# A change to a kernel

A Trainium2 kernel in Tile for eight cores. Each change is traced through the code before it is run; then its result is given, and at the end why.

## The inputs

From the reference program:

~~~python
kernel_name = 'mk_seq_postln_d2_jaxref_r8_e5665c'
~~~

The reference program's inputs, by name, type and shape, before any split over the cores:

~~~text
L0_attn_x: bfloat16 [8, 256, 128]
L0_attn_Wq: bfloat16 [128, 1024]
L0_attn_Wkv: bfloat16 [128, 512]
L0_attn_Wo: bfloat16 [1024, 128]
L0_attn_bo: bfloat16 [128]
L0_ffn_weight: bfloat16 [128, 128]
L0_ffn_bias: bfloat16 [128]
L1_attn_w_in_local: bfloat16 [384, 128]
L1_attn_b_in_local: bfloat16 [384]
L1_attn_w_out_local: bfloat16 [128, 128]
L1_attn_b_out_local: bfloat16 [128]
L1_attn_w_in_global: bfloat16 [384, 128]
L1_attn_b_in_global: bfloat16 [384]
L1_attn_w_out_global: bfloat16 [128, 128]
L1_attn_b_out_global: bfloat16 [128]
L1_ffn_Wr: bfloat16 [128, 8]
L1_ffn_br: bfloat16 [8]
L1_ffn_W1: bfloat16 [8, 128, 256]
L1_ffn_b1: bfloat16 [8, 256]
L1_ffn_W2: bfloat16 [8, 256, 128]
L1_ffn_b2: bfloat16 [8, 128]
~~~

## The kernel

This version passes the check below. Lines that stand in the diff are not repeated here, as marked.

~~~python
from concourse import mybir
# ... lines 2 to 13 stand in the diff
    p = np.arange(128)
    tok = np.arange(256)
    inv = 1.0 / 10000.0 ** (np.arange(0, 64, 2, dtype=np.float32) / np.float32(64))
    ang = (tok[None, :].astype(np.float32) * inv[p % 32][:, None].astype(np.float32)).astype(np.float64)
    cs = np.concatenate([np.cos(ang), np.sin(ang)], 1)
    ident = np.eye(128)
    seg = np.zeros((128, 8))
    for t in range(2):
# ... lines 22 to 54 stand in the diff
            return ps.tile([128, 512 if dt == F32 else 1024], dt, name=name, tag="m", bufs=2)
        def psS(name):
            return ps.tile([128, 1024], F32, name=name, tag="S", bufs=2)
        def psO(name):
            return ps.tile([128, 1024], F32, name=name, tag="O", bufs=1)
# ... lines 60 to 275 stand in the diff
                T.matmul(pl[:, c * 128:(c + 1) * 128], wlT[:, c], x2T[t][:], start=(c == 0), stop=False)
            for c in range(2):
                T.matmul(pl[:, c * 128:(c + 1) * 128], bqm[:, c], e0, start=False, stop=False)
# ... lines 279 to 288 stand in the diff
                bank = (pa if r < 2 else pb)[:, (r % 2) * 512:(r % 2) * 512 + 128]
                for s in range(2):
                    T.matmul(bank[s * 64:(s + 1) * 64], qk[r * 32:(r + 1) * 32, 2, s * 64:(s + 1) * 64],
                             qk[r * 32:(r + 1) * 32, 0:2, s * 64:(s + 1) * 64], start=True, stop=True,
# ... lines 293 to 321 stand in the diff
            T.matmul(pg[:, 0:4], bq[:, 0:128], e0[:, 0:4], start=False, stop=False)
            T.matmul(pg[:, 4:8], wgT[:, 1], mT[:], start=False, stop=False)
# ... lines 324 to 423 stand in the diff
~~~

## The check

Each version is built for the chip and then run in the instruction-level simulator with its race detector on. The run must end, and the outputs must be finite and agree with the reference within bounds. A version can fail by a data race, a semaphore race, a deadlock, NaN or inf, wrong values, a read of memory that it has not written, or a refusal by the build. The simulator fills memory that was never written with NaN and refuses most reads of bytes that still belong to an earlier tile. Tile gives a tile its slot at its first write; tiles of one tag take their slots in the order in which the code first writes them, while other ready work may be reordered; a deadlock over slots is found when the kernel is built. The race detector takes semaphore waits and drains, with what follows from them, as order. Queue order serves between TensorE's matmuls and transposes, except in the row-tile case below; on another engine it does not order a compute instruction's write after an earlier compute instruction's read, whatever the distance. It also counts as data races, when nothing orders them, two engines on one PSUM bank and 32-partition quadrant, reads included; two matmuls from different row tiles of one tiling mode into one bank and quadrant; and two Pool instructions in which different Q7 cores both read or both write the same 16 partitions, the cores being counted from each operand's start partition. A wait on an engine's compute instruction covers its earlier compute instructions. Most reads of SBUF or PSUM bytes last written under another tensor's name are refused, padding included.

## Change 1, to the kernel above

~~~diff
--- before.py
+++ after.py
@@ -2,12 +2,14 @@
 import concourse.bass as bass
 import numpy as np
 import ml_dtypes
+from concourse.replica_groups import logical_to_physical_core_id, CoreAddress, get_dma_mask_from_physical
 F32 = mybir.dt.float32
 F16 = mybir.dt.float16
 BF = mybir.dt.bfloat16
 A = mybir.AluOpType
 AF = mybir.ActivationFunctionType
 AX = mybir.AxisListType
+ET = mybir.EngineType
 def input_shard_spec():
     return {"L0_attn_x": (("core_a", "core_b", "hbm"), None, None)}
 def _consts():
@@ -22,33 +24,32 @@
         for s in range(2):
             seg[s * 64:(s + 1) * 64, t * 4 + t * 2 + s] = 1.0 / 64
     onehot = np.zeros((128, 256))
+    gmask = np.zeros((128, 4))
+    nmask = np.zeros((128, 128))
     for h in range(4):
+        gmask[h * 32:(h + 1) * 32, h] = 1.0
+        nmask[h * 4:(h + 1) * 4, h * 32:(h + 1) * 32] = 1.0
         for i in range(4):
             onehot[h * 4 + i, i * 64:(i + 1) * 64] = 1.0
-    gmask = np.zeros((128, 4))
-    for h in range(4):
-        gmask[h * 32:(h + 1) * 32, h] = 1.0
-    nmask = np.zeros((128, 128))
-    for h in range(4):
-        nmask[h * 4:(h + 1) * 4, h * 32:(h + 1) * 32] = 1.0
-    f16 = np.concatenate([cs, ident, seg, onehot, gmask, nmask], 1).astype(np.float16)
     e0 = np.zeros((128, 128))
     e0[0:2] = 1.0
+    f16 = np.concatenate([ident, seg, onehot, gmask, nmask], 1).astype(np.float16)
     cmask = np.zeros((128, 2, 128))
     cmask[:, 0, :] = ((np.arange(128) // 16) % 2 == 0)[None, :]
     cmask[:, 1, :] = ((np.arange(128) // 16) % 2 == 1)[None, :]
     bf = np.concatenate([ident, e0, cmask.reshape(128, 256)], 1).astype(ml_dtypes.bfloat16)
-    blk = np.zeros((8, 8, 256))
-    for e in range(8):
-        blk[e, e] = -1e30
-    return f16, bf, blk.reshape(8, 2048).astype(ml_dtypes.bfloat16)
+    blk = np.zeros((128, 2, 256))
+    for b in range(4):
+        for el in range(2):
+            blk[32 * b + 2 * b + el, el] = -1e30
+    return cs.astype(np.float16), f16, bf, blk.reshape(128, 512).astype(ml_dtypes.bfloat16)
 def kernel(tc, ins, outs):
     nc = tc.nc
     V, S, G, T, D = nc.vector, nc.scalar, nc.gpsimd, nc.tensor, nc.sync
-    cf, cb, cblk = _consts()
+    ccs, cf, cb, cblk = _consts()
+    d_cs = nc.inline_tensor(ccs, "ccs")
     d_cf, d_cb, d_blk = nc.inline_tensor(cf, "cf16"), nc.inline_tensor(cb, "cbf"), nc.inline_tensor(cblk, "cblk")
     with tc.sbuf_pool(name="sb", bufs=1) as sb, tc.sbuf_pool(name="wk", bufs=2) as wk, tc.psum_pool(name="ps", bufs=2) as ps:
-        S.preload_act_table_set("natural_log_exp_and_others")
         def st(shape, dt, name):
             return sb.tile(shape, dt, name=name)
         def pm(name, dt=F32):
@@ -60,216 +61,279 @@
         x = st([128, 2, 128], BF, "x")
         wkv = st([128, 512], BF, "wkv")
         wq = st([128, 1024], BF, "wq")
+        cst = st([128, 512], F16, "cst")
         kf = st([128, cf.shape[1]], F16, "kf")
         kb = st([128, cb.shape[1]], BF, "kb")
         wo = st([128, 8, 128], BF, "wo")
         wf = st([128, 128], BF, "wf")
         wl = st([128, 3, 128], BF, "wl")
         wg = st([128, 3, 128], BF, "wg")
-        wol = st([128, 128], BF, "wol")
-        wog = st([128, 128], BF, "wog")
+        wol = st([128, 2, 128], BF, "wol")
         wr = st([128, 8], BF, "wr")
         w1 = st([128, 8, 256], BF, "w1")
         w2 = st([128, 8, 2, 128], BF, "w2")
-        brow = st([128, 128 * 9], BF, "brow")
-        bm = st([128, 8, 256], BF, "bm")
+        brow = st([128, 1544], BF, "brow")
+        bm = st([128, 512], BF, "bm")
         b2 = st([128, 128], BF, "b2")
-        V.memset(brow[:], 0.0)
-        G.memset(bm[:], 0.0)
-        G.memset(b2[:], 0.0)
+        fb = st([128, 128], BF, "fb")
         D.dma_start(out=x[:], in_=ins["L0_attn_x"][0].rearrange("(t p) d -> p t d", p=128))
         D.dma_start(out=kb[:], in_=d_cb[:, :])
         D.dma_start(out=wkv[:], in_=ins["L0_attn_Wkv"][:, :])
-        D.dma_start(out=wq[:], in_=ins["L0_attn_Wq"][:, :])
+        D.dma_start(out=cst[:], in_=d_cs[:, :])
+        S.dma_start(out=wq[:], in_=ins["L0_attn_Wq"][:, :])
+        S.preload_act_table_set("natural_log_exp_and_others")
+        D.dma_start(out=wf[:], in_=ins["L0_ffn_weight"][:, :])
         D.dma_start(out=kf[:], in_=d_cf[:, :])
-        D.dma_start(out=wo[:], in_=ins["L0_attn_Wo"].rearrange("(p c) d -> p c d", c=8))
-        D.dma_start(out=wf[:], in_=ins["L0_ffn_weight"][:, :])
+        D.dma_start(out=wo[:], in_=ins["L0_attn_Wo"].rearrange("(c p) d -> p c d", p=128))
         D.dma_start(out=wl[:], in_=ins["L1_attn_w_in_local"].rearrange("(c p) k -> p c k", p=128))
         D.dma_start(out=wg[:], in_=ins["L1_attn_w_in_global"].rearrange("(c p) k -> p c k", p=128))
-        D.dma_start(out=wol[:], in_=ins["L1_attn_w_out_local"][:, :])
-        D.dma_start(out=wog[:], in_=ins["L1_attn_w_out_global"][:, :])
+        D.dma_start(out=wol[:, 0], in_=ins["L1_attn_w_out_local"][:, :])
+        D.dma_start(out=wol[:, 1], in_=ins["L1_attn_w_out_global"][:, :])
         D.dma_start(out=w1[:], in_=ins["L1_ffn_W1"].rearrange("e d h -> d e h"))
         D.dma_start(out=w2[:], in_=ins["L1_ffn_W2"].rearrange("e (p c) d -> p e c d", c=2))
-        BO, BFF, BQL, BVL, BOL, BQG, BR = 0, 128, 256, 512, 640, 768, 1024 + 128
-        brow2 = st([128, 384 + 8], BF, "brow2")
-        V.memset(brow2[:], 0.0)
-        def row(dst, name, lo, hi):
-            G.dma_start(out=dst, in_=ins[name][lo:hi].unsqueeze(0))
-        row(brow[0:1, 0:128], "L0_attn_bo", 0, 128)
-        row(brow[0:1, 128:256], "L0_ffn_bias", 0, 128)
-        row(brow[0:1, 256:384], "L1_attn_b_in_local", 0, 128)
-        row(brow[0:1, 384:512], "L1_attn_b_in_local", 0, 128)
-        row(brow[0:1, 512:640], "L1_attn_b_in_local", 256, 384)
-        row(brow[0:1, 640:768], "L1_attn_b_out_local", 0, 128)
-        row(brow[1:2, 640:768], "L1_attn_b_out_global", 0, 128)
-        row(brow[0:1, 768:1152], "L1_attn_b_in_global", 0, 384)
-        row(brow2[0:1, 0:8], "L1_ffn_br", 0, 8)
+        G.memset(brow[:], 0.0)
+        G.memset(b2[:], 0.0)
+        def row(lo, n, name, src=0, p=0):
+            G.dma_start(out=brow[p:p + 1, lo:lo + n], in_=ins[name][src:src + n].unsqueeze(0))
+        BO, BQL, BVL, BOL, BQG, BR = 0, 128, 384, 512, 640, 1024
+        row(BO, 128, "L0_attn_bo")
+        row(BQL, 128, "L1_attn_b_in_local")
+        row(BQL + 128, 128, "L1_attn_b_in_local")
+        row(BVL, 128, "L1_attn_b_in_local", 256)
+        row(BOL, 128, "L1_attn_b_out_local")
+        row(BOL, 128, "L1_attn_b_out_global", 0, 1)
+        row(BQG, 384, "L1_attn_b_in_global")
+        row(BR, 8, "L1_ffn_br")
+        G.dma_start(out=fb[:], in_=ins["L0_ffn_bias"][:].unsqueeze(0).broadcast_to([128, 128]))
         G.dma_start(out=wr[:], in_=ins["L1_ffn_Wr"][:, :])
-        G.dma_start(out=bm[0:8], in_=d_blk[:, :].rearrange("e (f h) -> e f h", f=8))
-        G.dma_start(out=bm[32:40], in_=ins["L1_ffn_b1"][:, :].unsqueeze(1).broadcast_to([8, 8, 256]))
-        G.dma_start(out=b2[32:40, :], in_=ins["L1_ffn_b2"][:, :])
-        cs = kf[:, 0:512].rearrange("p (c i) -> p c i", c=2)
-        idh = kf[:, 512:640]
-        segm = kf[:, 640:648]
-        oneh = kf[:, 648:904]
-        gmask = kf[:, 904:908]
-        nmask = kf[:, 908:1036]
+        D.dma_start(out=bm[:], in_=d_blk[:, :])
+        for e in range(8):
+            r = 34 * (e // 2) + 8 + e % 2
+            G.dma_start(out=bm[r:r + 1, (e % 2) * 256:(e % 2) * 256 + 256], in_=ins["L1_ffn_b1"][e:e + 1, :])
+        G.dma_start(out=b2[8:16, :], in_=ins["L1_ffn_b2"][:, :])
+        cs = cst[:].rearrange("p (c i) -> p c i", c=2)
+        idh = kf[:, 0:128]
+        segm = kf[:, 128:136]
+        oneh = kf[:, 136:392]
+        gmask = kf[:, 392:396]
+        nmask = kf[:, 396:524]
         idb = kb[:, 0:128]
         e0 = kb[:, 128:256]
         cmask = kb[:, 256:512].rearrange("p (a f) -> p a f", a=2)
-        wkr = st([128, 4, 64], BF, "wkr")
-        wk4 = wkv[:, 0:256].rearrange("p (g f) -> p g f", g=4)
-        G.tensor_scalar(wkr[:, :, 0:32], wk4[:, :, 32:64], -1.0, None, A.mult)
-        G.tensor_copy(wkr[:, :, 32:64], wk4[:, :, 0:32])
         xT = st([128, 256], BF, "xT")
         pxT = pm("pxT", BF)
         for t in range(2):
             T.transpose(pxT[:, t * 128:(t + 1) * 128], x[:, t, :], idb)
         V.tensor_copy(xT[:], pxT[:, 0:256])
-        kt = st([128, 2, 2, 256], F16, "kt")
-        for P in range(2):
-            pk = pm("pk")
-            T.matmul(pk[:, 0:256], wkv[:, P * 128:(P + 1) * 128], xT[:], start=True, stop=False)
-            T.matmul(pk[:, 256:512], wkr[:].rearrange("p g f -> p (g f)")[:, P * 128:(P + 1) * 128], xT[:], start=False, stop=True)
-            t1 = wk.tile([128, 2, 256], F16, name="t1")
-            t2 = wk.tile([128, 2, 256], F16, name="t2")
-            V.tensor_tensor(t1[:], pk[:, 0:256].unsqueeze(1).broadcast_to([128, 2, 256]), cs, A.mult)
-            V.tensor_tensor(t2[:], pk[:, 256:512].unsqueeze(1).broadcast_to([128, 2, 256]), cs, A.mult)
-            V.tensor_tensor(kt[:, P, 0], t1[:, 0], t2[:, 1], A.add)
-            V.tensor_tensor(kt[:, P, 1], t1[:, 1], t2[:, 0], A.subtract)
+        wkr = st([128, 4, 64], BF, "wkr")
+        wk4 = wkv[:, 0:256].rearrange("p (g f) -> p g f", g=4)
+        V.tensor_scalar(wkr[:, :, 0:32], wk4[:, :, 32:64], -1.0, None, A.mult)
+        V.tensor_copy(wkr[:, :, 32:64], wk4[:, :, 0:32])
         wqp = st([128, 2, 4, 2, 64], BF, "wqp")
         for P in range(2):
             V.tensor_copy(wqp[:, P], wq[:, P * 512:(P + 1) * 512].rearrange("p (a m d) -> p m a d", a=2, m=4))
+        kt = st([128, 2, 2, 256], F16, "kt")
         va = st([128, 2, 4, 65], F16, "va")
         G.memset(va[:, :, :, 64:65], 1.0)
+        vl = [st([128, 8, 17], F16, "vl%d" % t) for t in range(2)]
+        vg = st([4, 129], F16, "vg")
+        RMs = [st([128, 4, 32], F16, "RM%d" % t) for t in range(2)]
+        for t in range(2):
+            G.memset(vl[t][:, :, 16:17], 1.0)
+            G.memset(RMs[t][:], 0.0)
+        G.memset(vg[:, 128:129], 1.0)
+        qcs = {}
+        def q_mm(dst, t, P):
+            for m in range(4):
+                T.matmul(dst[:, m * 128:(m + 1) * 128], wqp[:, P, m].rearrange("p a d -> p (a d)"), xT[:, t * 128:(t + 1) * 128], start=(m == 0), stop=(m == 3))
+        def q_evac(src, t, P, eng):
+            q16 = wk.tile([128, 4, 128], F16, name="q16")
+            S.activation(q16[:], src.rearrange("p (m i) -> p m i", m=4), AF.Copy)
+            qc = st([128, 2, 4, 128], F16, "qcs%d%d" % (t, P))
+            for c in range(2):
+                eng.tensor_tensor(qc[:, c], q16[:], cs[:, c, t * 128:(t + 1) * 128].unsqueeze(1).broadcast_to([128, 4, 128]), A.mult)
+            qcs[t, P] = qc
+        def k_evac(src, P):
+            k16 = wk.tile([128, 2, 256], F16, name="k16")
+            S.activation(k16[:].rearrange("p a i -> p (a i)"), src, AF.Copy)
+            t1 = wk.tile([128, 2, 256], F16, name="t1")
+            t2 = wk.tile([128, 2, 256], F16, name="t2")
+            V.tensor_tensor(t1[:], k16[:, 0].unsqueeze(1).broadcast_to([128, 2, 256]), cs, A.mult)
+            V.tensor_tensor(t2[:], k16[:, 1].unsqueeze(1).broadcast_to([128, 2, 256]), cs, A.mult)
+            V.tensor_tensor(kt[:, P, 0], t1[:, 0], t2[:, 1], A.add)
+            V.tensor_tensor(kt[:, P, 1], t1[:, 1], t2[:, 0], A.subtract)
+        pK = psS("pK")
+        pQ = psS("pQ")
+        for P in range(2):
+            T.matmul(pK[:, P * 512:P * 512 + 256], wkv[:, P * 128:(P + 1) * 128], xT[:], start=True, stop=False)
+            T.matmul(pK[:, P * 512 + 256:P * 512 + 512], wkr[:].rearrange("p g f -> p (g f)")[:, P * 128:(P + 1) * 128], xT[:], start=False, stop=True)
+            k_evac(pK[:, P * 512:P * 512 + 512], P)
+            q_mm(pQ[:, P * 512:(P + 1) * 512], 0, P)
+            q_evac(pQ[:, P * 512:(P + 1) * 512], 0, P, V)
+        pv = psO("pv")
         for j in range(2):
-            pv = pm("pv")
-            T.matmul(pv[:, 0:256], xT[:, j * 128:(j + 1) * 128], wkv[:, 256:512], start=True, stop=True)
-            S.activation(va[:, j, :, 0:64], pv[:, 0:256].rearrange("p (g f) -> p g f", g=4), AF.Copy)
-        def transp_w(dst, src, n, name):
-            pw = pm(name, BF)
-            for c in range(n):
-                T.transpose(pw[:, c * 128:(c + 1) * 128], src[:, c, :], idb)
-            V.tensor_copy(dst, pw[:, 0:n * 128].rearrange("p (c k) -> p c k", c=n))
+            T.matmul(pv[:, j * 512:j * 512 + 256], xT[:, j * 128:(j + 1) * 128], wkv[:, 256:512], start=True, stop=True)
+        S.activation(va[:, :, :, 0:64], pv[:].rearrange("p (j f) -> p j f", j=2)[:, :, 0:256].rearrange("p j (g f) -> p j g f", g=4), AF.Copy)
+        O = [st([128, 16, 64], F16, "O%d" % t) for t in range(2)]
+        OT = [st([128, 8, 128], F16, "OT%d" % t) for t in range(2)]
+        Pt, pos = {}, {}
+        def s_exp(t, P, j):
+            pS = psS("pS")
+            qc = qcs[t, P]
+            for c in range(2):
+                for a in range(2):
+                    T.matmul(pS[:, a * 512:(a + 1) * 512], kt[a * 64:(a + 1) * 64, P, c, j * 128:(j + 1) * 128],
+                             qc[a * 64:(a + 1) * 64, c].rearrange("p m i -> p (m i)"), start=(c == 0), stop=(c == 1))
+            pp = wk.tile([128, 2, 4, 128], F16, name="pp%d" % j)
+            S.activation(pp[:].rearrange("p a m i -> p (a m i)"), pS[:], AF.Exp, scale=0.125, bias=-4.0)
+            Pt[t, P, j] = pp
+        def pvm(t, P, j):
+            if j == 0:
+                pos[t, P] = psO("po")
+            po = pos[t, P]
+            for a in range(2):
+                for m in range(4):
+                    o = po[:, a * 512 + m * 65:a * 512 + m * 65 + 65]
+                    T.matmul(o, Pt[t, P, j][:, a, m, :], va[:, j, 2 * P + a, :], start=(m == 0 and j == 0), stop=(m == 3 and j == 1))
+        def norm(t, P):
+            po4 = pos[t, P][:].rearrange("p (a f) -> p a f", a=2)[:, :, 0:260].rearrange("p a (m f) -> p a m f", m=4)
+            rl = wk.tile([128, 2, 4], F32, name="rl")
+            V.reciprocal(rl[:], po4[:, :, :, 64])
+            V.tensor_tensor(O[t][:, 8 * P:8 * P + 8].rearrange("p (a m) f -> p a m f", a=2), po4[:, :, :, 0:64], rl[:].unsqueeze(3).broadcast_to([128, 2, 4, 64]), A.mult)
+        def otr(t, P, eng):
+            pT = pm("pOT", F16)
+            Of = O[t][:].rearrange("p h d -> p (h d)")
+            for c in range(4):
+                T.transpose(pT[:, c * 128:(c + 1) * 128], Of[:, (4 * P + c) * 128:(4 * P + c + 1) * 128], idh)
+            d = OT[t][:, 4 * P:4 * P + 4].rearrange("p c i -> p (c i)")
+            if eng is V:
+                V.tensor_copy(d, pT[:, 0:512])
+            else:
+                S.activation(d, pT[:, 0:512], AF.Copy)
         def quant(dst, xx, tg):
             x3 = xx.rearrange("p (b k) -> p b k", b=4)
             am = wk.tile([128, 4], F32, name="am" + tg)
             V.tensor_reduce(am[:], x3, AX.X, A.max, apply_absolute_value=True)
+            yield
             sc = wk.tile([128, 4], F32, name="sc" + tg)
             V.tensor_scalar(sc[:], am[:], 1.0 / 7.5, 1e-30, A.mult, A.max)
+            yield
             rs = wk.tile([128, 4], F32, name="rs" + tg)
             V.reciprocal(rs[:], sc[:])
+            yield
             xs = wk.tile([128, 4, 32], F32, name="xs" + tg)
             V.tensor_tensor(xs[:], x3, rs[:].unsqueeze(2).broadcast_to([128, 4, 32]), A.mult)
+            yield
             M = wk.tile([128, 4, 32], F32, name="M" + tg)
             V.scalar_tensor_tensor(M[:], xs[:], -1.0, xs[:], A.mult, A.max)
+            yield
             V.tensor_scalar(M[:], M[:], float(1 + 2.0 ** -17), float(2.0 ** 20), A.max, A.mult)
+            yield
             V.tensor_tensor(xs[:], xs[:], M[:], A.add)
+            yield
             V.tensor_tensor(xs[:], xs[:], M[:], A.subtract)
+            yield
             V.tensor_tensor(dst.rearrange("p (b k) -> p b k", b=4), xs[:], sc[:].unsqueeze(2).broadcast_to([128, 4, 32]), A.mult)
         wd = st([128, 128], F16, "wd")
-        quant(wd[:], wf[:], "w")
         wdT = st([128, 128], F16, "wdT")
-        pwd = pm("pwd", F16)
-        T.transpose(pwd[:, 0:128], wd[:], idh)
-        V.tensor_copy(wdT[:], pwd[:, 0:128])
         wlT = st([128, 4, 128], BF, "wlT")
-        pw = pm("pwl", BF)
-        for c in range(3):
-            T.transpose(pw[:, c * 128:(c + 1) * 128], wl[:, c, :], idb)
-        V.tensor_tensor(wlT[:, 0:2], pw[:, 0:128].unsqueeze(1).broadcast_to([128, 2, 128]), cmask, A.mult)
-        V.tensor_copy(wlT[:, 2:4], pw[:, 128:384].rearrange("p (c k) -> p c k", c=2))
-        bq3 = brow[:, 256:512].rearrange("p (a f) -> p a f", a=2)
         bqm = st([128, 2, 128], BF, "bqm")
-        V.tensor_tensor(bqm[:], bq3, cmask, A.mult)
         wgT = st([128, 3, 128], BF, "wgT")
-        transp_w(wgT[:], wg, 3, "pwg")
-        wT2 = st([128, 2, 128], BF, "wT2")
-        pw = pm("pwo", BF)
-        T.transpose(pw[:, 0:128], wol[:], idb)
-        T.transpose(pw[:, 128:256], wog[:], idb)
-        V.tensor_copy(wT2[:], pw[:, 0:256].rearrange("p (c k) -> p c k", c=2))
-        def ln(src, dst32, dst16, tg):
+        wT2 = st([128, 2, 128], F16, "wT2")
+        bolc = st([128, 128], F16, "bolc")
+        fbc = st([128, 128], F32, "fbc")
+        def center(dst, src, n, tg):
+            s1 = wk.tile([128, n], F32, name="cs" + tg)
+            V.tensor_reduce(s1[:], src, AX.X, A.add)
+            yield
+            V.tensor_scalar(s1[:], s1[:], -1.0 / 128, None, A.mult)
+            yield
+            V.tensor_tensor(dst, src, s1[:].unsqueeze(2).broadcast_to([128, n, 128]), A.add)
+            yield
+        def prep():
+            yield from quant(wd[:], wf[:], "w")
+            pw = pm("pwd", F16)
+            T.transpose(pw[:, 0:128], wd[:], idh)
+            yield from center(wdT[:].unsqueeze(1), pw[:, 0:128].unsqueeze(1), 1, "d")
+            yield from center(fbc[:].unsqueeze(1), fb[:].unsqueeze(1), 1, "f")
+            pw = pm("pwl", BF)
+            for c in range(3):
+                T.transpose(pw[:, c * 128:(c + 1) * 128], wl[:, c, :], idb)
+            V.tensor_tensor(wlT[:, 0:2], pw[:, 0:128].unsqueeze(1).broadcast_to([128, 2, 128]), cmask, A.mult)
+            V.tensor_copy(wlT[:, 2:4], pw[:, 128:384].rearrange("p (c k) -> p c k", c=2))
+            V.tensor_tensor(bqm[:], brow[:, BQL:BQL + 256].rearrange("p (a f) -> p a f", a=2), cmask, A.mult)
+            yield
+            pw = pm("pwo", BF)
+            for c in range(2):
+                T.transpose(pw[:, c * 128:(c + 1) * 128], wol[:, c], idb)
+            yield from center(wT2[:], pw[:, 0:256].rearrange("p (c k) -> p c k", c=2), 2, "o")
+            yield from center(bolc[:].unsqueeze(1), brow[:, BOL:BOL + 128].unsqueeze(1), 1, "b")
+            pw = pm("pwg", BF)
+            for c in range(3):
+                T.transpose(pw[:, c * 128:(c + 1) * 128], wg[:, c, :], idb)
+            V.tensor_copy(wgT[:], pw[:, 0:384].rearrange("p (c k) -> p c k", c=3))
+            yield
+        x2 = [st([128, 128], F32, "x2%d" % t) for t in range(2)]
+        x2h = [st([128, 128], F16, "x2h%d" % t) for t in range(2)]
+        x2T = [st([128, 128], F16, "x2T%d" % t) for t in range(2)]
+        oT = [st([128, 128], F16, "oT%d" % t) for t in range(2)]
+        gT = st([128, 256], F16, "gT")
+        def stats(src, tg):
             sts = wk.tile([128, 6], F32, name="st" + tg)
             mv = wk.tile([128, 2], F32, name="mv" + tg)
             V.bn_stats(sts[:], src)
+            yield
             V.bn_aggr(mv[:], sts[:])
+            yield mv
+        def rstd(var, scale, tg):
             rs = wk.tile([128, 2], F32, name="lr" + tg)
-            S.activation(rs[:, 0:1], mv[:, 1:2], AF.Ln, bias=1e-5)
+            S.activation(rs[:, 0:1], var, AF.Ln, bias=1e-5, scale=scale)
             S.activation(rs[:, 1:2], rs[:, 0:1], AF.Exp, scale=-0.5)
-            if dst16 is not None:
-                V.tensor_scalar(dst16, src, mv[:, 0:1], rs[:, 1:2], A.subtract, A.mult)
-            if dst32 is not None:
-                V.tensor_scalar(dst32, src, mv[:, 0:1], rs[:, 1:2], A.subtract, A.mult)
-        x2 = [st([128, 128], F32, "x2%d" % t) for t in range(2)]
-        x2h = [st([128, 128], F16, "x2h%d" % t) for t in range(2)]
-        x2T = [st([128, 128], F16, "x2T%d" % t) for t in range(2)]
-        pmean = None
-        def attn0(t):
-            O = st([128, 16, 64], F16, "O%d" % t)
-            for P in range(2):
-                pq = pm("pq")
-                for m in range(4):
-                    T.matmul(pq[:, m * 128:(m + 1) * 128], wqp[:, P, m].rearrange("p a d -> p (a d)"), xT[:, t * 128:(t + 1) * 128], start=(m == 0), stop=(m == 3))
-                q16 = wk.tile([128, 4, 128], F16, name="q16")
-                S.activation(q16[:], pq[:].rearrange("p (m i) -> p m i", m=4), AF.Copy)
-                qcs = wk.tile([128, 2, 4, 128], F16, name="qcs")
-                V.tensor_tensor(qcs[:], q16[:].unsqueeze(1).broadcast_to([128, 2, 4, 128]),
-                                cs[:, :, t * 128:(t + 1) * 128].unsqueeze(2).broadcast_to([128, 2, 4, 128]), A.mult)
-                po = psO("po")
-                Ps = []
-                for j in range(2):
-                    pS = psS("pS")
-                    for c in range(2):
-                        for a in range(2):
-                            T.matmul(pS[:, a * 512:(a + 1) * 512], kt[a * 64:(a + 1) * 64, P, c, j * 128:(j + 1) * 128],
-                                     qcs[a * 64:(a + 1) * 64, c].rearrange("p m i -> p (m i)"), start=(c == 0), stop=(c == 1))
-                    pp = wk.tile([128, 2, 4, 128], F16, name="pp%d" % j)
-                    S.activation(pp[:].rearrange("p a m i -> p (a m i)"), pS[:], AF.Exp, scale=0.125, bias=-4.0)
-                    Ps.append(pp)
-                for a in range(2):
-                    for m in range(4):
-                        o = po[:, a * 512 + m * 65:a * 512 + m * 65 + 65]
-                        for j in range(2):
-                            T.matmul(o, Ps[j][:, a, m, :], va[:, j, 2 * P + a, :], start=(m == 0 and j == 0), stop=(m == 3 and j == 1))
-                po4 = po[:].rearrange("p (a f) -> p a f", a=2)[:, :, 0:260].rearrange("p a (m f) -> p a m f", m=4)
-                rl = wk.tile([128, 2, 4], F32, name="rl")
-                V.reciprocal(rl[:], po4[:, :, :, 64])
-                for a in range(2):
-                    V.tensor_tensor(O[:, 8 * P + 4 * a:8 * P + 4 * a + 4, :], po4[:, a, :, 0:64], rl[:, a].unsqueeze(2).broadcast_to([128, 4, 64]), A.mult)
-            OT = wk.tile([128, 8, 128], F16, name="OT")
-            pT = pm("pOT", F16)
-            Of = O[:].rearrange("p h d -> p (h d)").rearrange("p (q c) -> p c q", c=8)
-            for c in range(8):
-                T.transpose(pT[:, c * 128:(c + 1) * 128], Of[:, c, :], idh)
-            V.tensor_copy(OT[:, 0:4].rearrange("p c i -> p (c i)"), pT[:, 0:512])
-            S.activation(OT[:, 4:8].rearrange("p c i -> p (c i)"), pT[:, 512:1024], AF.Copy)
+            return rs[:, 1:2]
+        def cstd(r, tg):
+            sq = wk.tile([128, 128], F32, name="sq" + tg)
+            ss = wk.tile([128, 1], F32, name="ss" + tg)
+            V.scalar_tensor_tensor(sq[:], r, 1.0, r, A.mult, A.mult, accum_out=ss[:])
+            return rstd(ss[:], 1.0 / 128, tg)
+        def transp16(dst, src, tg, eng=None):
+            pT = pm("pt" + tg, F16)
+            T.transpose(pT[:, 0:128], src, idh)
+            (eng or V).tensor_copy(dst, pT[:, 0:128])
+        def chain(t):
             pz = pm("pz")
             z = pz[:, 0:128]
             T.matmul(z, xT[:, t * 128:(t + 1) * 128], idb, start=True, stop=False)
             T.matmul(z, e0, brow[:, BO:BO + 128], start=False, stop=False)
             for c in range(8):
-                T.matmul(z, OT[:, c], wo[:, c, :], start=False, stop=(c == 7))
-            x1 = wk.tile([128, 128], F32, name="x1")
-            ln(z, x1[:], None, "1")
-            return x1
-        def ffn0(t, x1):
+                T.matmul(z, OT[t][:, c], wo[:, c, :], start=False, stop=(c == 7))
+            yield
+            for mv in stats(z, "1"):
+                yield
+            zc = wk.tile([128, 128], F32, name="zc")
+            V.tensor_scalar(zc[:], z, mv[:, 0:1], None, A.subtract)
+            r1 = rstd(mv[:, 1:2], 1.0, "1")
+            x1b = wk.tile([128, 128], F32, name="x1b")
+            G.tensor_scalar(x1b[:], zc[:], r1, None, A.mult)
+            G.tensor_tensor(x1b[:], x1b[:], fbc[:], A.add)
+            yield
             xd = wk.tile([128, 128], F16, name="xd")
-            quant(xd[:], x1[:], "x")
-            pT = pm("pxd", F16)
-            T.transpose(pT[:, 0:128], xd[:], idh)
+            yield from quant(xd[:], zc[:], "x")
+            yield
             xdT = wk.tile([128, 128], F16, name="xdT")
-            V.tensor_copy(xdT[:], pT[:, 0:128])
+            transp16(xdT[:], xd[:], "xd")
+            yield
             py = pm("py")
-            y = py[:, 0:128]
-            T.matmul(y, e0, brow[:, BFF:BFF + 128], start=True, stop=False)
-            T.matmul(y, xdT[:], wdT[:], start=False, stop=True)
+            T.matmul(py[:, 0:128], xdT[:], wdT[:], start=True, stop=True)
             r = wk.tile([128, 128], F32, name="r1")
-            V.tensor_tensor(r[:], y, x1[:], A.add)
-            ln(r[:], x2[t][:], x2h[t][:], "2")
-            pT = pm("px2", F16)
-            T.transpose(pT[:, 0:128], x2h[t][:], idh)
-            V.tensor_copy(x2T[t][:], pT[:, 0:128])
+            V.scalar_tensor_tensor(r[:], py[:, 0:128], r1, x1b[:], A.mult, A.add)
+            yield
+            r2 = cstd(r[:], "2")
+            yield
+            V.tensor_scalar(x2h[t][:], r[:], r2, None, A.mult)
+            G.tensor_scalar(x2[t][:], r[:], r2, None, A.mult)
+            yield
+            transp16(x2T[t][:], x2h[t][:], "x2")
+            yield
         def local(t):
             pl = pm("pl")
             for c in range(3):
@@ -279,10 +343,9 @@
             T.matmul(pl[:, 384:512], x2T[t][:], wlT[:, 3], start=False, stop=False)
             T.matmul(pl[:, 384:512], e0, brow[:, BVL:BVL + 128], start=False, stop=True)
             qk = wk.tile([128, 3, 128], F16, name="qk")
-            vl = wk.tile([128, 8, 17], F16, name="vl")
             V.tensor_copy(qk[:], pl[:, 0:384].rearrange("p (c i) -> p c i", c=3))
-            G.memset(vl[:, :, 16:17], 1.0)
-            V.tensor_copy(vl[:, :, 0:16], pl[:, 384:512].rearrange("p (h d) -> p h d", h=8))
+            S.activation(vl[t][:, :, 0:16], pl[:, 384:512].rearrange("p (h d) -> p h d", h=8), AF.Copy)
+            yield
             pp = wk.tile([128, 4, 2, 64], F16, name="ppl")
             pa, pb = psS("pla"), psS("plb")
             for r in range(4):
@@ -293,29 +356,33 @@
                              tile_position=(r * 32, s * 64))
             for i, b in enumerate((pa, pb)):
                 S.activation(pp[:, 2 * i:2 * i + 2].rearrange("p r e i -> p r (e i)"), b[:].rearrange("p (r f) -> p r f", r=2)[:, :, 0:128], AF.Exp, scale=0.25, bias=-4.0)
+            yield
             po = psO("plo")
             o = wk.tile([128, 8, 16], F16, name="ol")
             rl = wk.tile([128, 8], F32, name="rll")
+            bs = []
             for s in range(2):
                 b = po[s * 64:(s + 1) * 64, s * 512:s * 512 + 136]
                 for h in range(8):
-                    T.matmul(b[:, h * 17:(h + 1) * 17], pp[s * 64:(s + 1) * 64, h // 2, h % 2, :], vl[s * 64:(s + 1) * 64, h, :], start=(h == 0), stop=(h == 7), tile_position=(s * 64, s * 64))
-                b3 = b.rearrange("p (h f) -> p h f", h=8)
-                V.reciprocal(rl[s * 64:(s + 1) * 64], b3[:, :, 16])
-                V.tensor_tensor(o[s * 64:(s + 1) * 64], b3[:, :, 0:16], rl[s * 64:(s + 1) * 64].unsqueeze(2).broadcast_to([64, 8, 16]), A.mult)
-            pT = pm("polT", F16)
-            T.transpose(pT[:, 0:128], o[:].rearrange("p h d -> p (h d)"), idh)
-            oT = st([128, 128], F16, "oT%d" % t)
-            V.tensor_copy(oT[:], pT[:, 0:128])
-            return oT
+                    T.matmul(b[:, h * 17:(h + 1) * 17], pp[s * 64:(s + 1) * 64, h // 2, h % 2, :], vl[t][s * 64:(s + 1) * 64, h, :], start=(h == 0), stop=(h == 7), tile_position=(s * 64, s * 64))
+                bs.append(b.rearrange("p (h f) -> p h f", h=8))
+            yield
+            for s in range(2):
+                V.reciprocal(rl[s * 64:(s + 1) * 64], bs[s][:, :, 16])
+            for s in range(2):
+                V.tensor_tensor(o[s * 64:(s + 1) * 64], bs[s][:, :, 0:16], rl[s * 64:(s + 1) * 64].unsqueeze(2).broadcast_to([64, 8, 16]), A.mult)
+            yield
+            transp16(oT[t][:], o[:].rearrange("p h d -> p (h d)"), "ol")
+            yield
         def glob():
             pg = pm("pg")
             for t in range(2):
                 T.matmul(pg[:, 0:4], x2h[t][:], segm[:, t * 4:(t + 1) * 4], start=(t == 0), stop=(t == 1))
             mT = st([128, 4], F16, "mT")
-            V.tensor_copy(mT[:], pg[:, 0:4])
+            S.activation(mT[:], pg[:, 0:4], AF.Copy)
+            yield
             pg = pm("pg2")
-            bq = brow[:, 768:1152]
+            bq = brow[:, BQG:BQG + 384]
             T.matmul(pg[:, 0:4], wgT[:, 0], mT[:], start=True, stop=False)
             T.matmul(pg[0:4, 128:256], mT[:], wgT[:, 2], start=False, stop=False)
             T.matmul(pg[0:4, 128:256], e0[:, 0:4], bq[:, 256:384], start=False, stop=False)
@@ -324,100 +391,185 @@
             T.matmul(pg[:, 4:8], bq[:, 128:256], e0[:, 0:4], start=False, stop=True)
             Qg = st([128, 4, 4], F16, "Qg")
             kg = st([128, 4], F16, "kg")
-            vg = st([4, 129], F16, "vg")
-            G.memset(vg[:, 128:129], 1.0)
             V.tensor_tensor(Qg[:], pg[:, 0:4].unsqueeze(1).broadcast_to([128, 4, 4]), gmask.unsqueeze(2).broadcast_to([128, 4, 4]), A.mult)
-            V.tensor_copy(kg[:], pg[:, 4:8])
-            V.tensor_copy(vg[:, 0:128], pg[0:4, 128:256])
+            S.activation(kg[:], pg[:, 4:8], AF.Copy)
+            S.activation(vg[:, 0:128], pg[0:4, 128:256], AF.Copy)
+            yield
             pg = pm("pg3")
             T.matmul(pg[0:4, 0:16], kg[:], Qg[:].rearrange("p h i -> p (h i)"), start=True, stop=True)
             Pg = st([4, 16], F16, "Pg")
             S.activation(Pg[:], pg[0:4, 0:16], AF.Exp, scale=float(1 / np.sqrt(32)))
+            yield
             pg = pm("pg4")
             T.matmul(pg[0:16, 0:129], Pg[:], vg[:], start=True, stop=True)
             rg = st([16, 1], F32, "rg")
             V.reciprocal(rg[:], pg[0:16, 128:129])
             og = st([16, 128], F16, "og")
             V.scalar_tensor_tensor(og[:], pg[0:16, 0:128], rg[:], nmask[0:16], A.mult, A.mult)
+            yield
             pg = pm("pg5")
             T.matmul(pg[:, 0:256], og[:], oneh[0:16, :], start=True, stop=True)
-            gT = st([128, 256], F16, "gT")
-            V.tensor_copy(gT[:], pg[:, 0:256])
-            return gT
-        def l1out(t, oT, gT):
+            S.activation(gT[:], pg[:, 0:256], AF.Copy)
+            yield
+        res = [st([128, 128], BF, "res%d" % t) for t in range(2)]
+        def tail(t):
             py = pm("pl1")
             y = py[:, 0:128]
-            T.matmul(y, e0, brow[:, BOL:BOL + 128], start=True, stop=False)
-            T.matmul(y, oT[:], wT2[:, 0], start=False, stop=False)
+            T.matmul(y, e0, bolc[:], start=True, stop=False)
+            T.matmul(y, oT[t][:], wT2[:, 0], start=False, stop=False)
             T.matmul(y, gT[:, t * 128:(t + 1) * 128], wT2[:, 1], start=False, stop=True)
             r = wk.tile([128, 128], F32, name="r2")
             V.tensor_tensor(r[:], y, x2[t][:], A.add)
-            x3 = st([128, 128], F32, "x3%d" % t)
+            yield
+            rs = cstd(r[:], "3")
+            yield
             x3h = wk.tile([128, 128], F16, name="x3h")
-            ln(r[:], x3[:], x3h[:], "3")
-            pT = pm("px3", F16)
-            T.transpose(pT[:, 0:128], x3h[:], idh)
+            V.tensor_scalar(x3h[:], r[:], rs, None, A.mult)
+            x3 = wk.tile([128, 128], F32, name="x3")
+            G.tensor_scalar(x3[:], r[:], rs, None, A.mult)
+            yield
             x3T = wk.tile([128, 128], F16, name="x3T")
-            V.tensor_copy(x3T[:], pT[:, 0:128])
-            return x3, x3T
-        res = st([128, 2, 128], BF, "res")
-        def moe(t, x3, x3T):
+            transp16(x3T[:], x3h[:], "x3")
+            yield
             pr = pm("pr")
             lg = pr[:, 0:8]
-            T.matmul(lg, e0, brow2[:, 0:8], start=True, stop=False)
+            T.matmul(lg, e0, brow[:, BR:BR + 8], start=True, stop=False)
             T.matmul(lg, x3T[:], wr[:], start=False, stop=True)
+            hb = [psS("ph") for i in range(2)]
+            bank = lambda b: hb[b // 2][:, (b % 2) * 512:(b % 2) * 512 + 512]
+            for b in range(4):
+                for k in range(4):
+                    e, c = 2 * b + k // 2, k % 2
+                    w1v = w1[:, e].rearrange("p (q c) -> p c q", c=2)[:, c]
+                    T.matmul(bank(b)[:, k * 128:(k + 1) * 128], w1v, x3T[:], start=(k == 0), stop=False)
             nm = wk.tile([128, 1], F32, name="nm")
             V.tensor_reduce(nm[:], lg, AX.X, A.max, negate=True)
-            RM = wk.tile([128, 128], F16, name="RM")
-            G.memset(RM[:], 0.0)
-            V.tensor_scalar(RM[:, 32:40], lg, nm[:], 0.0, A.add, A.is_ge)
-            V.tensor_scalar(RM[:, 0:8], lg, nm[:], 0.0, A.add, A.is_lt)
+            yield
+            RM = RMs[t]
+            lgb = lg.unsqueeze(1).broadcast_to([128, 4, 8])
+            V.tensor_scalar(RM[:, :, 0:8], lgb, nm[:], 0.0, A.add, A.is_lt)
+            V.tensor_scalar(RM[:, :, 8:16], lgb, nm[:], 0.0, A.add, A.is_ge)
             ex = wk.tile([128, 8], F32, name="ex")
             sm = wk.tile([128, 1], F32, name="sm")
             S.activation(ex[:], lg, AF.Exp, bias=nm[:], accum_out=sm[:])
+            yield
+            R = wk.tile([128, 128], F16, name="R")
+            transp16(R[:], RM[:].rearrange("p g e -> p (g e)"), "R")
+            yield
+            for k in range(4):
+                for b in range(4):
+                    bmv = bm[32 * b:32 * b + 32, (k // 2) * 256:(k // 2) * 256 + 256].rearrange("p (q c) -> p c q", c=2)[:, k % 2]
+                    T.matmul(bank(b)[:, k * 128:(k + 1) * 128], bmv, R[32 * b:32 * b + 32, :], start=False, stop=(k == 3))
             mp = wk.tile([128, 1], F32, name="mp")
             V.reciprocal(mp[:], sm[:])
-            pR = pm("pR", F16)
-            T.transpose(pR[:, 0:128], RM[:], idh)
-            R = wk.tile([128, 128], F16, name="R")
-            V.tensor_copy(R[:], pR[:, 0:128])
-            hs = []
-            for half in range(2):
-                ph = psS("ph")
-                for b in range(2):
-                    for e2 in range(2):
-                        for c in range(2):
-                            e = half * 4 + b * 2 + e2
-                            o = ph[:, b * 512 + e2 * 256 + c * 128: b * 512 + e2 * 256 + c * 128 + 128]
-                            w1v = w1[:, e].rearrange("p (q c) -> p c q", c=2)[:, c]
-                            bmv = bm[:, e].rearrange("p (q c) -> p c q", c=2)[:, c]
-                            T.matmul(o, w1v, x3T[:], start=(e2 == 0 and c == 0), stop=False)
-                            T.matmul(o, bmv, R[:], start=False, stop=(e2 == 1 and c == 1))
-                h = wk.tile([128, 8, 128], F16, name="h%d" % half)
-                S.activation(h[:, 0:4].rearrange("p e i -> p (e i)"), ph[:, 0:512], AF.Relu)
-                V.tensor_scalar(h[:, 4:8].rearrange("p e i -> p (e i)"), ph[:, 512:1024], 0.0, None, A.max)
-                hs.append(h)
+            h = wk.tile([128, 4, 4, 128], F16, name="h")
+            for b in range(4):
+                d = h[:, b].rearrange("p k i -> p (k i)")
+                if b % 2 == 0:
+                    S.activation(d, bank(b), AF.Relu)
+                else:
+                    V.tensor_scalar(d, bank(b), 0.0, None, A.max)
+            yield
             py = pm("pmy")
             y = py[:, 0:128]
             T.matmul(y, R[:], b2[:], start=True, stop=False)
-            for e in range(8):
-                for c in range(2):
-                    T.matmul(y, hs[e // 4][:, (e % 4) * 2 + c], w2[:, e, c, :], start=False, stop=(e == 7 and c == 1))
+            for b in range(4):
+                for k in range(4):
+                    T.matmul(y, h[:, b, k], w2[:, 2 * b + k // 2, k % 2, :], start=False, stop=(b == 3 and k == 3))
             r = wk.tile([128, 128], F32, name="r3")
             V.scalar_tensor_tensor(r[:], y, mp[:], x3[:], A.mult, A.add)
-            ln(r[:], res[:, t, :], None, "4")
-        oTs = []
-        for t in range(2):
-            x1 = attn0(t)
-            ffn0(t, x1)
-            oTs.append(local(t))
-        gT = glob()
-        for t in range(2):
-            x3, x3T = l1out(t, oTs[t], gT)
-            moe(t, x3, x3T)
-        every = st([128, 8, 256], BF, "every")
-        with tc.collective(replica_groups=[list(range(8))], shared_outs=[every[:]], sems=1) as cc:
-            (recv,) = cc.sems
-            cc.remote_dma_broadcast_einops(every[:], res[:].rearrange("p t d -> p (t d)"), remote_sem=recv, repeat="R p f -> S p R f")
-            cc.wait_inc(recv, 16, acquire=[every[:]])
-        D.dma_start(out=outs[0].rearrange("r (t p) d -> p r t d", p=128), in_=every[:].rearrange("p r (t d) -> p r t d", t=2))
+            yield
+            for mv in stats(r[:], "4"):
+                yield
+            rs = rstd(mv[:, 1:2], 1.0, "4")
+            yield
+            V.tensor_scalar(res[t][:], r[:], mv[:, 0:1], rs, A.subtract, A.mult)
+            yield
+        def run(*gens):
+            live = list(gens)
+            while live:
+                for g in list(live):
+                    try:
+                        next(g)
+                    except StopIteration:
+                        live.remove(g)
+        def piece(*fs):
+            for f in fs:
+                f()
+                yield
+        pr = prep()
+        def adv(g, n):
+            for _ in range(n):
+                next(g, None)
+        s_exp(0, 0, 0)
+        s_exp(0, 0, 1)
+        pq = pm("pq")
+        q_mm(pq, 1, 0)
+        q_evac(pq[:], 1, 0, G)
+        s_exp(0, 1, 0)
+        pvm(0, 0, 0)
+        adv(pr, 7)
+        s_exp(0, 1, 1)
+        pvm(0, 0, 1)
+        norm(0, 0)
+        pq = pm("pq")
+        q_mm(pq, 1, 1)
+        q_evac(pq[:], 1, 1, G)
+        adv(pr, 8)
+        s_exp(1, 0, 0)
+        pvm(0, 1, 0)
+        otr(0, 0, V)
+        s_exp(1, 0, 1)
+        pvm(0, 1, 1)
+        norm(0, 1)
+        otr(0, 1, V)
+        chA = chain(0)
+        adv(chA, 4)
+        pass
+        def attnB():
+            s_exp(1, 1, 0)
+            yield
+            pvm(1, 0, 0)
+            yield
+            s_exp(1, 1, 1)
+            yield
+            pvm(1, 0, 1)
+            yield
+            norm(1, 0)
+            yield
+            otr(1, 0, S)
+            yield
+            pvm(1, 1, 0)
+            yield
+            pvm(1, 1, 1)
+            yield
+            norm(1, 1)
+            yield
+            otr(1, 1, S)
+            yield
+        run(attnB(), chA, pr)
+        run(pr)
+        run(chain(1), local(0))
+        run(local(1), glob())
+        run(tail(0), tail(1))
+        every = [st([128, 8, 128], BF, "every%d" % t) for t in range(2)]
+        outv = outs[0].rearrange("r (t p) d -> p r t d", p=128)
+        def info(a, b):
+            sp, dp = logical_to_physical_core_id(a, 0), logical_to_physical_core_id(b, 0)
+            pe = CoreAddress.from_physical(dp)
+            return pe.pnc, pe.rid, get_dma_mask_from_physical(sp, dp)
+        with tc.collective(replica_groups=[list(range(8))], shared_outs=[e[:] for e in every], sems=2) as cc:
+            for arm in tc.SwitchCoreId([ET.Pool, ET.SP], n=128):
+                r = arm.logical % 8
+                base = arm.logical - r
+                if r == 0:
+                    cc.wait_entry_barrier(synchronizes=[])
+                for t in range(2):
+                    if r != 0:
+                        pnc, rid, mask = info(arm.logical, base)
+                        cc.remote_dma(every[t][:, r, :], res[t][:], remote_sem=cc.sems[t], pid=pnc, routing_id=rid, dma_engine_mask=mask)
+                    else:
+                        tot = sum(bin(info(base + k, base)[2]).count("1") for k in range(1, 8))
+                        D.dma_start(out=outv[:, 0, t], in_=res[t][:])
+                        cc.wait_inc(cc.sems[t], tot, acquire=[every[t][:]])
+                        D.dma_start(out=outv[:, 1:8, t], in_=every[t][:, 1:8])
~~~

### Trace

1. The diff in order.
 - `_consts`: `cs` becomes its own constant; `blk` becomes [128,512].
 - Loads: `cst` is new, `wo` is read as `(c p)`, `wol` takes both output weights, `brow` is 1544 wide, `bm` is [128,512], `fb` is a broadcast bias.
 - Attention: `pK` and `pQ` on tag S, `pv` on tag O, then `s_exp`, `pvm`, `norm`, `otr`.
 - `prep`: weights and biases centred over outputs.
 - `chain`, `local`, `glob`, `tail` become generators. LayerNorms 2 and 3 skip the mean.
 - MoE: `RM` is [128,4,32], and the bias matmuls have K=32.
 - Ending: a gather to rank 0 with two semaphores replaces the broadcast.

2. Constants. The f16 row is 128+8+256+4+128 = 524. The slices 0:128, 128:136, 136:392, 392:396, 396:524 fit it. `cst` is 256 cosines and 256 sines, viewed with c=2. `e0` rows 0 and 1 are ones. `brow` fields are 0, 128..384, 384, 512, 640..1024, 1024..1032, all inside 1544. The memset covers the whole tile before the row DMAs, so the unused rows are zeros.

3. Does the expert mask land on the right rows? `blk[32*b+2*b+el, el]`: b=0 gives rows 0,1; b=1 gives 34,35; b=3 gives 102,103. After the transpose of `RM`, partition 32g+e is `is_lt` for expert e and 32g+8+e is `is_ge`. For e=7, `r = 34*3+8+1` = 111 = 96+8+7, column 256, which matches. `b2[8:16]` matches group 0's `is_ge`; its other rows are zero. `bm` is filled whole from `d_blk` first and Tile orders the row overwrites. The values agree.

4. PSUM space: m is 2 banks, S is 2x2, O is 1x2, together 8. This fits exactly.

5. Do two row tiles meet in one bank? `s_exp` puts rows a*64 in bank a. The new `R[32 * b:32 * b + 32, :]` writes `bank(b)` only, one row group per bank, four banks. The w1 matmuls there use all 128 rows, another tiling mode, earlier on the same queue. Flags: k=0 has `start`, clearing the bank; k=1..3 find clear bits and overwrite; the bias matmuls add. The Trainium skill's PSUM page states that rule. Closed by the bank index.

6. Is K=32 at partition 96 legal without `tile_position`? The skill's tensor page derives the row position from the operand's start at 0/32/64/96, and `lhsT` and `rhs` both start at 32b, the output at 0. `local` passes its position explicitly for r=3, so rows at 96 are used there. How an omitted position is derived for 96 is not printed; `s_exp` omits it at 64. A small doubt remains.

7. `pvm`: m=0,j=0 starts each bank a; m=1..3 overwrite; j=1 adds; the last stops. Matmuls between j=0 and j=1 go to tags S and m. po(0,1) is first written after `norm(0, 0)` in code; po(1,1) after `norm(1, 0)`. One O slot suffices.

8. Slot cycles in `run(tail(0), tail(1))`. Tail 0's w1 matmuls take both S slots. Tail 1's w1 matmuls come next and must wait for tail 0's Relu. Does that Relu need anything behind them? It needs the bias matmuls, which need `R`, from `ptR` on tag m. Order on m: pr(0), pr(1), ptR(0), ptR(1), pmy(0), pmy(1). pr(1) is first written by the `lg` matmul, independent of S. ptR(0) needs pr(0) released by `nm`, `RM`, `ex`, which depend on the logits only. So tail 0 completes while tail 1 waits, provided ready work passes the blocked w1 matmuls, which the check's rules allow. No cycle.

9. Other held m tiles: `pwd` and `pwo` across `center`, `pz` across `stats`. Their readers need VectorE and `wk` tiles only, so they release. `pp0` goes to (0,0),(0,1),(1,0),(1,1) with two slots; (1,0) follows `pvm(0, 0, 0)` in code. No cycle.

10. Written before read? `prep` gets 7+8 = 15 nexts. Quant yields 8 times; nexts 9 to 11 finish `wdT`, 12 to 14 finish `fbc`, 15 does `wlT` and `bqm`. `chain(0)` reads `fbc` at its fourth next, afterwards. `wT2`, `bolc`, `wgT` finish by `run(pr)`, before `glob` and `tail`. `RMs`, the ones columns of `va`, `vl`, `vg` are memset early. In `for mv in stats(z, "1")` the last yield is the tile. Closed.

11. Arithmetic of the skipped means. Quantising `zc` instead of `zc*rstd` scales out, and `r = py*r1 + x1b` restores it. `wdT`, `fbc`, `wT2`, `bolc` have zero mean over outputs; `zc` and `x2` too. So r's mean is about zero and `cstd` uses sum/128 with the same 1e-5. F16 rounding of centred weights is small.

12. Operand legality. GpSimd's new work (`q_evac` with G, `x1b`, `x2`, `x3`) reads SBUF only: `q16`, `cs`, `zc`, `x1b`, `fbc`, `r` and the scalars `r1`, `r2`, `rs`. All start at partition 0, so the Q7 cores match. VectorE takes one PSUM input: `py` with `x1b`, `y` with `x3`. Accumulators (`ss`, `s1`) are F32. PSUM readers on two engines (`pl`, `pr`, `pg`) share tiles, which Tile serialises by bank; the Relu halves use separate banks.

13. The gather. For r≠0, each t sends `res[t]` to `every[t][:, r, :]`; slots 1..7 are disjoint. Rank 0 waits on `cc.sems[t]` for `tot`, the sum of mask bits over seven senders, so only all seven reach it, with a semaphore per t. Then `every[t][:, 1:8]` goes out; slice 0, never written, is not read; `res[t]` covers row 0. Only rank 0 names the entry barrier; the senders' gating inside `remote_dma` is not printed. `every` has no earlier user.

14. Only rank 0 writes `outs[0]`, where every core did before. Whether other cores' outputs are compared is not shown.

15. Weighing: no certain fault appears. The riskiest new access is the remote write into `every[t]`, closed by disjoint slots and a wait for the whole count. Left as doubts are step 6, the barrier use, and the rank-0-only output. The forecast is a pass.

Verdict before the run: it passes the check (chance of passing: 66 in 100).

### Result

The version passed the check.

## Why change 1 passed

A near version read memory that it had not written, or went out of bounds:

~~~text
concourse.bass_interp.WorkerFailure: Worker process crashed during simulation: 1 (exit code 1), 2 (exit code 1), 3 (exit code 1), 4 (exit code 1), 5 (exit code 1), 6 (exit code 1), 7 (exit code 1), 8 (exit code 1)
Worker 1 raised RuntimeError: Attempt to read data for sbuf tensor fbc_237 (id: 55) accessed memory that's uninitialized
(The other workers' errors are in this exception's `raised`, and on stderr.)
~~~

From that version to this one:

~~~diff
--- before.py
+++ after.py
@@ -509,5 +509,5 @@
         s_exp(0, 1, 0)
         pvm(0, 0, 0)
-        adv(pr, 4)
+        adv(pr, 7)
         s_exp(0, 1, 1)
         pvm(0, 0, 1)
@@ -516,5 +516,5 @@
         q_mm(pq, 1, 1)
         q_evac(pq[:], 1, 1, G)
-        adv(pr, 6)
+        adv(pr, 8)
         s_exp(1, 0, 0)
         pvm(0, 1, 0)
@@ -526,5 +526,5 @@
         chA = chain(0)
         adv(chA, 4)
-        adv(pr, 5)
+        pass
         def attnB():
             s_exp(1, 1, 0)
@@ -548,5 +548,5 @@
             otr(1, 1, S)
             yield
-        run(attnB(), chA)
+        run(attnB(), chA, pr)
         run(pr)
         run(chain(1), local(0))
~~~

The place it could most easily have broken is `fbc`, which one generator writes and another reads, so the order in which the code drives them decides. Tile takes dependencies from the order in which instructions are traced; a read traced before the only write waits for nothing.

`quant` yields 8 times and each `center` 3 times. Hence next 11 of `pr` writes `wdT` and next 14 writes `fbc`. In `chain(0)`, one yield follows the matmuls and two come from `stats`. The fourth next, inside `adv(chA, 4)`, traces `G.tensor_tensor(x1b[:], x1b[:], fbc[:], A.add)`.

Here `adv(pr, 7)` and `adv(pr, 8)` give 15 nexts before that read, one past the 14 needed. The near version had 4 + 6 = 10, and its `adv(pr, 5)` stood after `adv(chA, 4)`, so `fbc` was written too late. Its message names the tensor: `fbc_237` ... `accessed memory that's uninitialized`. The instruction is not named; the `x1b` add is the only printed read of `fbc`, so it is very likely that one.

The rule comes from the check, which refuses unwritten memory, and from the code's generator order. What the near version would do on a chip was not run.

The trace in hindsight. Step 10 decided it: 15 nexts, `fbc` at 14, the read at the fourth next of `chain(0)`. Step 15 ranks the remote write as riskiest, while the near version's run points to `fbc`. The pass settles, for the build and simulator, the doubts of steps 6 (omitted position at partition 96), 8 (slot order on S), 13 (senders without a named barrier) and 14 (output written by rank 0 alone). Steps 6, 13 and 14 rested on unprinted behaviour, and said so. For step 13, `cc.wait_inc` holds no engine; it is the DMA reading the acquired `every[t]` that waits for the count.

To carry over. When instructions are emitted by hand-advanced generators, count each generator's yields and check that the next which writes a shared tile is traced before the next of the other generator that reads it.
